# A change to a kernel

A Trainium2 kernel in raw Bass. Each change is traced through the code before it is run; then its result is given, and at the end why.

## The inputs

From the reference program:

~~~python
kernel_name = 'mk_perceiver_d4_seqx_r8_5e0c7f'
~~~

The reference program's inputs, by name, type and shape:

~~~text
x: float32 [128, 32, 128]
ctx_2048: float32 [128, 257, 256]
mask_BxS2_if0: int32 [128, 257]
L0_xattn_W_in: float32 [128, 128]
L0_xattn_b_in: float32 [128]
L0_xattn_g_res: float32 [128]
L0_xattn_g_init: float32 [256]
L0_attn_Wq: float32 [128, 128]
L0_attn_Wk: float32 [128, 32]
L0_attn_Wv: float32 [128, 32]
L0_attn_Wo: float32 [128, 128]
L0_ffn_w_q: float32 [128, 2048]
L0_ffn_bn_gamma: float32 [2048]
L0_ffn_bn_beta: float32 [2048]
L0_ffn_keys: float32 [8, 32, 2, 128]
L0_ffn_down_embed: float32 [1024, 128]
L0_ffn_up_embed: float32 [1024, 128]
L1_xattn_w_qkv: float32 [384, 128]
L1_xattn_w_proj: float32 [128, 128]
L1_xattn_b_proj: float32 [128]
L1_attn_W_in: float32 [128, 512]
L1_attn_conv_w: float32 [256, 1, 4]
L1_attn_W_x: float32 [256, 32]
L1_attn_W_dt: float32 [16, 256]
L1_attn_b_dt: float32 [256]
L1_attn_W_Bp: float32 [16, 256]
L1_attn_D_param: float32 [256]
L1_attn_W_out: float32 [256, 128]
L1_ffn_W_fc: float32 [512, 128]
L1_ffn_ln_w: float32 [512]
L1_ffn_ln_b: float32 [512]
L1_ffn_W_proj: float32 [128, 512]
L2_xattn_Wq: float32 [128, 1024]
L2_xattn_Wkv: float32 [256, 2048]
L2_xattn_null_kv: float32 [2, 64]
L2_xattn_Wout: float32 [1024, 128]
L2_xattn_ln_scale: float32 [128]
L2_xattn_ln_bias: float32 [128]
L2_attn_Wq: float32 [128, 128]
L2_attn_bq: float32 [128]
L2_attn_Wk: float32 [128, 128]
L2_attn_bk: float32 [128]
L2_attn_Wv: float32 [128, 128]
L2_attn_bv: float32 [128]
L2_attn_temperature: float32 [16, 1, 1]
L2_ffn_w1: float32 [512, 128]
L2_ffn_b1: float32 [512]
L2_ffn_w2: float32 [128, 512]
L2_ffn_b2: float32 [128]
L3_xattn_W_in: float32 [128, 128]
L3_xattn_b_in: float32 [128]
L3_xattn_g_res: float32 [128]
L3_xattn_g_init: float32 [256]
L3_attn_Wf: float32 [128, 1, 1]
L3_attn_Wi: float32 [128, 1, 1]
L3_attn_Wh: float32 [128, 1, 1]
L3_ffn_W_lin: float32 [128, 128]
L3_ffn_b_lin: float32 [128]
L3_ffn_gate_w: float32 [8, 128]
L3_ffn_left: float32 [8, 128, 4]
L3_ffn_right: float32 [8, 4, 128]
~~~

## The kernel

This version passes the check below. Parts that the changes do not touch are left out, as marked.

~~~python
from contextlib import ExitStack
import concourse.bass as bass
import numpy as np
from concourse import mybir
F32 = mybir.dt.float32
BF16 = mybir.dt.bfloat16
I32 = mybir.dt.int32
U32 = mybir.dt.uint32
ALU = mybir.AluOpType
ACT = mybir.ActivationFunctionType
X = mybir.AxisListType.X
XY = mybir.AxisListType.XY
ds = bass.ds
B, SEQ, D = 128, 32, 128
CTX, CD = 257, 256
P = 128
BT = P // SEQ
TILES = B * SEQ // P
HEADS = 16
G = 4
# ... lines 21 to 41 left out
    scale = 1.0 / np.sqrt(hd)
# ... lines 43 to 49 left out
    return np.concatenate([c[n].astype(np.float32) for n in CONST_WIDTHS], axis=1)
class Core:
    def __init__(self, nc, dram, ctx):
        self.nc, self.dram, self.sems = nc, dram, []
# ... lines 54 to 58 left out
        self.eps = ctx.enter_context(nc.sbuf_tensor("eps", [P, 1], F32))
        self.half = ctx.enter_context(nc.sbuf_tensor("minus_half", [P, 1], F32))
        self.psum = ctx.enter_context(nc.psum_tensor("psum", [P, 8, 512], F32))
    def c(self, name):
        return self.const[:, CONST_AT[name]:CONST_AT[name] + CONST_WIDTHS[name]]
    def sem(self, name):
        handle = self.nc.alloc_semaphore(name=name)
        self.sems.append(handle)
        return handle
# ... lines 68 to 72 left out
    def __init__(self, core, stage, name, S, bank, transposed=True, rms=False, pack=1):
        nc = core.nc
        self.core, self.nc, self.S, self.bank, self.rms, self.pack = core, nc, S, bank, rms, pack
        sb = lambda n, w: stage.enter_context(nc.sbuf_tensor(f"{name}_front_{n}_sb", [P, S, w], F32))
# ... lines 77 to 79 left out
            self.xnT = sb("xnT", P)
        self.moments, self.rstd_done, self.normed, self.turned, self.xnT_done = (
            core.sem(f"{name}_front_{n}") for n in ("moments", "rstd_done", "normed", "turned", "xnT_done"))
    def streams(self, only):
        return range(self.S) if only is None else range(only, only + 1)
    def dve_moments(self, dve, n, only=None):
# ... lines 86 to 91 left out
    def pool_rstd(self, pool, n, only=None):
        streams = self.streams(only)
        lo, hi, count = streams[0], streams[-1] + 1, len(streams)
# ... lines 95 to 97 left out
        eps, half = spread_s(self.core.eps), spread_s(self.core.half)
# ... lines 99 to 107 left out
    def dve_normalise(self, dve, n, only=None):
# ... lines 109 to 112 left out
    def pe_transpose(self, pe, n, only=None):
# ... lines 114 to 117 left out
    def act_copy(self, act, n, only=None):
# ... lines 119 to 134 left out
    nc, dram = core.nc, core.dram
    LOADS = 4
    with ExitStack() as st:
        sb = lambda n, shape, dt=F32: st.enter_context(nc.sbuf_tensor(f"start_{n}", shape, dt))
# ... lines 139 to 251 left out
    nc, dram = core.nc, core.dram
    S, PACK = 8, 4
    with ExitStack() as st:
        sb = lambda n, shape, dt=F32: st.enter_context(nc.sbuf_tensor(f"{name}_{n}", shape, dt))
# ... lines 256 to 262 left out
        front = Front(core, st, name, S, lambda s: core.psum[:, s // PACK, s % PACK * P:s % PACK * P + P], rms=True,
                      pack=PACK)
        out = lambda u: core.psum[:, 2 + u, :].rearrange("p (s d) -> p s d", d=D)
        w_in, w_done, copied, patch_done, x_b_done, out_done, added = (core.sem(f"{name}_{n}") for n in (
            "w_in", "w_done", "copied", "patch_done", "x_b_done", "out_done", "added"))
# ... lines 268 to 338 left out
    nc, dram = core.nc, core.dram
    S = 4
    with ExitStack() as st:
        sb = lambda n, shape, dt=F32: st.enter_context(nc.sbuf_tensor(f"{name}_{n}", shape, dt))
# ... lines 343 to 351 left out
        prob = sb("prob", [P, S, HEADS, SEQ])
# ... lines 353 to 358 left out
        front = Front(core, st, name, S, bank_a)
# ... lines 360 to 500 left out
def product_key_experts(core, name):
    nc, dram = core.nc, core.dram
    H, K, TOP, KG = 8, 32, 8, 16
    E = K * K
    with ExitStack() as outer:
        keep = lambda n, shape, dt=F32: outer.enter_context(nc.sbuf_tensor(f"{name}_{n}", shape, dt))
# ... lines 507 to 512 left out
        S, RING = 2, 4
        sb = keep
# ... lines 515 to 517 left out
        best = sb("best", [P, S, H, TOP])
# ... lines 519 to 521 left out
        bias = sb("bias", [P, S, H])
        sums = sb("sums", [P, RING, K, K])
        prob = sb("prob", [P, RING, E])
        weight = sb("weight", [P, E])
        value = sb("value", [P, S, E])
# ... lines 527 to 532 stand in the diff
             "simmed", "sims_ready", "valued", "gelued", "cut", "exped", "inverted", "shared", "biased", "summed", "probs", "used",
             "kept", "mixed", "out_done"))
        block = outer.enter_context(nc.Block())
        def over_tiles(eng, phase):
            phase(0, 0, False, True)
            with eng.Fori(0, TILES // 2 - 1) as it:
                phase(1 + 2 * it, 1, True, True)
                phase(2 + 2 * it, 0, True, True)
            phase(TILES - 1, 1, True, False)
        @block.gpsimd
        def _(pool):
            def phase(t, s, before, after):
# ... lines 545 to 551 stand in the diff
                    if after and h == 0:
# ... lines 553 to 556 left out
        def _(act):
            def shift_exp(t):
                act.wait_ge(cut, t + 1)
                nc.scalar.activation(shift[:, :, :], shift[:, :, :], ACT.Exp).then_inc(exped, 1)
            def gelu(t, s):
                act.wait_ge(valued, t + 1)
                nc.scalar.activation(value[:, s, :], pair(2 * s), ACT.Gelu_apprx_tanh).then_inc(gelued, 1)
            def phase(t, s, before, after):
# ... lines 565 to 576 stand in the diff
                        front.act_copy(act, t + s, only=1 - s)
                if after:
# ... lines 579 to 585 left out
        def _(dve):
# ... lines 587 to 614 left out
            def weigh(t, s):
                dve.wait_ge(gelued, t + 1)
                dve.wait_ge(used, (t + 1) * H + RING)
                nc.vector.tensor_tensor(weight[:, :], pair(2 * s), value[:, s, :], ALU.mult).then_inc(mixed, 1)
            def phase(t, s, before, after):
                o = 1 - s
# ... lines 621 to 630 stand in the diff
                        front.dve_normalise(dve, t + s, only=o)
                    if after and h == 3:
# ... lines 633 to 656 left out
        def _(pe):
# ... lines 658 to 670 left out
            def phase(t, s, before, after):
                o = 1 - s
# ... lines 673 to 681 stand in the diff
                    last.then_inc(used, 1)
                    if after and h == 1:
# ... lines 684 to 686 left out
                    if before and h == 3:
                        output(t - 1)
                    if after and h == 4:
# ... lines 690 to 696 stand in the diff
            over_tiles(pe, phase)
            output(TILES - 1)
def query_keys(core, name, w_sim, b_sim, down, up, experts_in):
    nc, dram = core.nc, core.dram
    S, KG, K = 4, 16, 32
    TOKENS = B * SEQ
    with ExitStack() as st:
        sb = lambda n, shape, dt=F32: st.enter_context(nc.sbuf_tensor(f"{name}_keys_{n}", shape, dt))
# ... lines 705 to 719 left out
        front = Front(core, st, f"{name}1", S, None, transposed=False)
# ... lines 721 to 809 left out
def context_attention(core, name):
    nc, dram = core.nc, core.dram
    KEYS = CTX + SEQ
    scale = 8 ** -0.5
    with ExitStack() as outer:
# ... lines 815 to 828 stand in the diff
        nmax = keep("nmax", [P, 2, G])
        total = keep("total", [P, 2, G])
# ... lines 831 to 833 left out
        endT = keep("endT", [P, 2, 2, P])
# ... lines 835 to 837 left out
        scores = lambda g: core.psum[:, g, 0:KEYS]
        turned_bank = lambda k: core.psum[:, 4 + k, :].rearrange("p (g w) -> p g w", g=G)
        turned_end = core.psum[:, 6, 0:2 * P].rearrange("p (s w) -> p s w", s=2)
        mix = lambda g: core.psum[32 * g:32 * g + 32, 7, 0:P]
# ... lines 842 to 847 stand in the diff
             "copied0", "copied1", "end_copied", "mixed", "joined", "out_done"))
        block = outer.enter_context(nc.Block())
        def over_tiles(eng, tile):
            tile(0, False, False)
            with eng.Fori(1, TILES - 1) as t:
                tile(t, True, False)
            tile(TILES - 1, True, True)
# ... lines 855 to 859 left out
        def _(sp):
            def load_k(t, b):
                sp.dma_start(k_all[:, b, 0:CTX],
                             dram["ctx_T"][ds(t * BT + b, 1), 0:D, :].rearrange("a c m -> (a c) m")).then_inc(k_in[b], 16)
# ... lines 864 to 886 stand in the diff
                pool.wait_ge(scored, t * BT + b - BT + 1 + BT)
# ... lines 888 to 890 left out
                nc.gpsimd.tensor_copy(k_all[:, b, CTX:KEYS], kT[:, ds(t, 1), cols]).then_inc(prepared, 1)
# ... lines 892 to 900 left out
            def tile(t, before, last):
                for b in range(BT):
                    spread_inverse(t, b)
                    if ahead(t, b, last, 2):
                        prepare(*ahead(t, b, last, 2))
# ... lines 906 to 918 left out
            def tile(t, before, last):
                for b in range(BT):
                    if ahead(t, b, last, 1):
                        exps(*ahead(t, b, last, 1))
                    act.wait_ge(turned0, t * BT + b + 1)
                    nc.scalar.copy(probT[:, b % 2, 0, :, :], turned_bank(0)).then_inc(copied0, 1)
                    act.wait_ge(turned_tail, t * BT + b + 1)
                    nc.scalar.copy(endT[:, b % 2, :, :], turned_end).then_inc(end_copied, 1)
# ... lines 927 to 950 left out
            def tile(t, before, last):
                for b in range(BT):
                    invert(t, b)
                    if ahead(t, b, last, 1):
                        maxes(*ahead(t, b, last, 1))
                    dve.wait_ge(turned1, t * BT + b + 1)
                    nc.vector.tensor_copy(probT[:, b % 2, 1, :, :], turned_bank(1)).then_inc(copied1, 1)
                    if b:
                        join(t, b - 1, before)
                    elif before:
                        join(t - 1, BT - 1, before)
# ... lines 962 to 967 left out
        def _(pe):
# ... lines 969 to 990 left out
            def project(t):
                nc.tensor.matmul(OUT, attnT[:, :], w_proj[:, :], start=True, stop=False)
                nc.tensor.matmul(OUT, core.ones[0:1, :], b_proj[:, :], start=False, stop=True).then_inc(out_done, 1)
            def mix_values(t, b, before):
                n = t * BT + b
                pe.wait_ge(joined, n)
                if b == 0 and before:
                    project(t - 1)
# ... lines 999 to 1005 stand in the diff
                for k in range(2):
                    for g in range(G):
# ... lines 1008 to 1014 stand in the diff
                for b in range(BT):
                    pe.wait_ge(exped, t * BT + b + 1)
                    if ahead(t, b, last, 1):
                        score(*ahead(t, b, last, 1))
                    turn(t, b)
                    if b:
                        mix_values(t, b - 1, before)
                    elif before:
                        mix_values(t - 1, BT - 1, before)
            pe.sem_inc(scored, BT)
            pe.sem_inc(spread_out, 2)
            pe.sem_inc(mixed, 2)
            for done in (copied0, copied1, end_copied):
                pe.sem_inc(done, 1)
            pe.wait_ge(w_in, 48)
            score(0, 0)
            over_tiles(pe, tile)
# ... lines 1032 to 1042 stand in the diff
        @block.sync
# ... lines 1044 to 1049 stand in the diff
                front.pool_rstd(pool, it * S)
        tiles = lambda t: t.rearrange("p (t w) -> p t w", w=P)
        @block.scalar
        def _(act):
            with act.Fori(0, TILES // S) as it:
                front.act_copy(act, it * S)
                for u in range(U):
                    act.wait_ge(made, it * U + u + 1)
                    nc.scalar.activation(qT[:, ds(it * S + 4 * u, 4), :], tiles(core.psum[:, 2 + u, :]), ACT.Copy,
                                         scale=scale).then_inc(q_done, 1)
# ... lines 1060 to 1084 left out
def gated_scan(core, name):
    nc, dram = core.nc, core.dram
    V, W, C, N = 2, 4, 2, 512
    S = V * W
    R = 16
    with ExitStack() as st:
        sb = lambda n, shape, dt=F32: st.enter_context(nc.sbuf_tensor(f"{name}_{n}", shape, dt))
        w_in = sb("w_in", [D, 2 * C, P])
# ... lines 1093 to 1110 left out
        front = Front(core, st, name, S, lambda s: bank(s // W, 0)[:, s % W * P:(s % W + 1) * P], transposed=False)
        xnT = sb("xnT", [D, V, N])
# ... lines 1113 to 1259 left out
def ternary_ffn(core, name):
    nc, dram = core.nc, core.dram
    S, H = 4, 512
    C = H // P
    with ExitStack() as st:
        sb = lambda n, shape, dt=F32: st.enter_context(nc.sbuf_tensor(f"{name}_{n}", shape, dt))
        w_fc = sb("w_fc", [D, H])
        w_proj = sb("w_proj", [P, C, D])
        ln_w = sb("ln_w", [P, C])
        ln_b = sb("ln_b", [P, C])
        row = sb("row", [1, D])
# ... lines 1271 to 1279 left out
        front = Front(core, st, name, S, bank_a)
# ... lines 1281 to 1391 left out
def wide_context_attention(core, name):
    with ExitStack() as outer:
        keep = lambda n, shape, dt=F32: outer.enter_context(core.nc.sbuf_tensor(f"{name}_{n}", shape, dt))
        m_h = keep("m_h", [D, HEADS, CD])
        u_h = keep("u_h", [P, 2, HEADS, D])
# ... lines 1397 to 1406 stand in the diff
    with ExitStack() as st:
        sb = lambda n, shape, dt=F32: st.enter_context(nc.sbuf_tensor(f"{name}_{n}", shape, dt))
        wq, wk, wv, wo = sb("wq", [F, HEADS, D]), sb("wk", [F, HEADS, CD]), sb("wv", [F, HEADS, CD]), sb("wo", [F, HEADS, D])
        null = sb("null", [F, 2])
        diag = sb("diag", [F, HEADS * HEADS])
        ctx_last = sb("ctx_last", [P, 2, B])
        rows = sb("rows", [B, HEADS, D])
        rows_made, rows_done, rows_out = (core.sem(f"{name}_{n}") for n in ("rows_made", "rows_done", "rows_out"))
        qk_in, vo_in, diag_done, m_made, m_out, u_made, u_out, null_made = (core.sem(f"{name}_{n}") for n in (
# ... lines 1416 to 1418 left out
        def _(sp):
# ... lines 1420 to 1422 left out
            for s in range(2):
                for g in range(2):
                    h = 8 * s + 4 * g
                    sp.dma_start(last_rows[:, g, s, :, :], rows[:, h:h + 4, :]).then_inc(rows_out, 16)
            sp.wait_ge(rows_out, 64)
        @block.scalar
        def _(act):
            load(act, [(wv[:, :, :], dram[f"{name}_WvT"]), (wo[:, :, :], dram[f"{name}_Wo"])], vo_in)
            for k in range(8):
                act.wait_ge(m_made, k + 1)
# ... lines 1433 to 1439 stand in the diff
            nc.vector.memset(diag[:, :], 0.0)
            dve.drain()
            dve.wait_ge(qk_in, 64)
            for s in range(2):
                for g in range(2):
                    first = (8 * s + 4 * g) * HEADS + 8 * g + 4 * s
# ... lines 1446 to 1456 left out
        def _(pe):
# ... lines 1458 to 1478 left out
            last.then_inc(null_made, 1)
            pe.wait_ge(u_out, 8)
            for k in range(4):
                for c in range(2):
                    last = nc.tensor.matmul(core.psum[:, 4 + k, :], ctx_last[:, c, :],
# ... lines 1484 to 1494 stand in the diff
            with pool.Fori(0, TILES // S) as it:
                front.pool_rstd(pool, it * S)
        @block.scalar
        def _(act):
            with act.Fori(0, TILES // S) as it:
                for u in range(U):
# ... lines 1501 to 1506 stand in the diff
                front.dve_moments(dve, it * S)
                dve.wait_ge(front.xnT_done, it * S + S)
                front.dve_normalise(dve, it * S)
        @block.tensor
        def _(pe):
            pe.sem_inc(front.xnT_done, S)
# ... lines 1513 to 1519 stand in the diff
    UNITS = 2 * BT
    TAIL = (BT + 1) * HEADS
    sb = lambda n, shape, dt=F32: st.enter_context(nc.sbuf_tensor(f"{name}_{n}", shape, dt))
# ... lines 1523 to 1530 stand in the diff
    total = sb("total", [P, 2, 2])
# ... lines 1532 to 1537 left out
    z_stats, z_mv, z_var = sb("z_stats", [P, 6]), sb("z_mv", [P, 2]), sb("z_var", [P, 2])
# ... lines 1539 to 1569 stand in the diff
        load(sp, [(ln_scale[:, :], dram[f"{name}_ln_scale"].to_broadcast([P, D])),
                  (ln_bias[:, :], dram[f"{name}_ln_bias"].to_broadcast([P, D])),
                  (tail_w[BT * HEADS:TAIL, :], v_null[:, :])], ln_in)
        def load_ctx(t, b):
            sp.wait_ge(mixed, t * UNITS + 2 * b + 2)
            seq = t * BT + b
            row = dram["ctx_2048"][ds(seq, 1), :, :].rearrange("a m c -> (a m) c")
            for dst, src in ((ctxT[:, b, :, :], dram["ctx_T"][ds(seq, 1), :, :].rearrange("a (k c) m -> c (a k) m", c=P)),
                             (ctx[:, b, :, :], row[0:2 * P, :].rearrange("(k m) c -> m k c", m=P))):
                sp.dma_start(dst, src).then_inc(ctx_in[b], 16)
        def send_tail(t):
            sp.wait_ge(out_done, t + 1)
            sp.dma_start(tail_w[0:BT * HEADS, :],
                         last_rows[ds(t * BT, BT), :, :, :, :].rearrange("b g s h e -> (b g s h) e")).then_inc(tail_in, 16)
            sp.wait_ge(lastT_done, (t + 1) * UNITS)
            for b in range(BT):
                sp.dma_start(tailT[b * HEADS:(b + 1) * HEADS, b * SEQ:(b + 1) * SEQ],
# ... lines 1587 to 1594 stand in the diff
                load_ctx(t + 1, b)
            send_tail(t)
            load_ctx(t + 1, BT - 1)
# ... lines 1598 to 1609 stand in the diff
            pool.drain()
            nc.gpsimd.tensor_tensor(z_var[:, 1:2], z_var[:, 0:1], core.half[:, :], ALU.pow)
            pool.drain()
            nc.gpsimd.tensor_scalar(z[:, :], z[:, :], z_mv[:, 0:1], z_var[:, 1:2], ALU.subtract, ALU.mult)
            pool.drain()
            nc.gpsimd.tensor_tensor(z[:, :], z[:, :], ln_scale[:, :], ALU.mult)
            pool.drain()
# ... lines 1617 to 1633 stand in the diff
            s = u % 2
            act.wait_ge(maxed, t * UNITS + u + 1)
            for g in range(2):
# ... lines 1637 to 1645 stand in the diff
                b, s = u // 2, u % 2
                act.wait_ge(turned, n + u + 1)
                if before and u == 0:
                    act.wait_ge(tail_in, t * 16 * TAIL_DMAS)
                nc.scalar.copy(lastT[:, s * G:(s + 1) * G, b, :],
# ... lines 1651 to 1662 stand in the diff
    @block.vector
    def _(dve):
        def q_copy(t, p, k):
# ... lines 1666 to 1673 stand in the diff
            s = u % 2
            dve.wait_ge(exped, t * UNITS + u + 1)
# ... lines 1676 to 1679 left out
            nc.vector.tensor_tensor(tail[:, s, :].rearrange("p (g k) -> p g k", g=2), prob[:, s, :, 2 * P:KEYS],
                                    total[:, s, :].rearrange("p (g k) -> p g k", k=1).to_broadcast([P, 2, 2]),
                                    ALU.mult).then_inc(scaled, 1)
        def tile(t, p, before, after):
            n = t * UNITS
            for u in range(UNITS):
                s = u % 2
                dve.wait_ge(turned, n + u + 1)
# ... lines 1688 to 1693 stand in the diff
                    dve.wait_ge(z_used, t)
                    dve.wait_ge(out_done, t + 1)
                    nc.vector.tensor_copy(z[:, :], OUT).then_inc(z_copied, 1)
                    dve.drain()
# ... lines 1698 to 1708 stand in the diff
        over_tiles(dve, tile)
# ... lines 1710 to 1716 left out
    @block.tensor
# ... lines 1718 to 1745 stand in the diff
                for h in range(HEADS):
                    nc.tensor.matmul(OUT, mixed_ctx[:, c, h, :], u_h[:, c, h, :], start=(c + h == 0), stop=False)
            pe.wait_ge(tail_in, (t + 1) * 16 * TAIL_DMAS)
            nc.tensor.matmul(OUT, tailT[:, :], tail_w[:, :], start=False, stop=True).then_inc(out_done, 1)
        def tile(t, p, before, after):
            n = t * UNITS
            for u in range(UNITS):
                b, s = u // 2, u % 2
                pe.wait_ge(scaled, n + u + 1)
                for g in range(2):
                    for k in range(2):
                        nc.tensor.transpose(TURNED[:, k * 2 * P + g * P:k * 2 * P + (g + 1) * P],
# ... lines 1758 to 1776 stand in the diff
                for c in range(2):
                    dst = MIX[:, c * 2 * P:(c + 1) * 2 * P]
                    for k in range(2):
                        last = nc.tensor.matmul(dst, ctx[:, b, k, c * P:(c + 1) * P], probT[:, s, k, :],
# ... lines 1781 to 1793 stand in the diff
        output(TILES - 1)
def folded_attention(core, name):
    nc, dram = core.nc, core.dram
    S = 4
    CH = S * BT
    with ExitStack() as st:
        sb = lambda n, shape, dt=F32: st.enter_context(nc.sbuf_tensor(f"{name}_{n}", shape, dt))
# ... lines 1801 to 1804 left out
        bias = sb("bias", [P, 3 * D])
# ... lines 1806 to 1808 left out
        rows = sb("rows", [P, 2, 3, CH, SEQ])
# ... lines 1810 to 1813 left out
        prob = sb("prob", [P, S, HEADS, SEQ])
# ... lines 1815 to 1820 left out
        front = Front(core, st, name, S, bank_a)
# ... lines 1822 to 1984 left out
def quantised_ffn(core, name):
    nc, dram = core.nc, core.dram
    S, H = 4, 512
# ... lines 1988 to 1990 left out
        sb = lambda n, shape, dt=F32: st.enter_context(nc.sbuf_tensor(f"{name}_{n}", shape, dt))
# ... lines 1992 to 2008 left out
        scale = sb("scale", [P, 2])
        q = sb("q", [P, S, H])
        qT = sb("qT", [P, S, C, P], BF16)
        bank_a = lambda s: core.psum[:, 2 * s, :]
        bank_b = lambda s: core.psum[:, 2 * s + 1, :]
        front = Front(core, st, name, S, bank_a, transposed=False)
# ... lines 2015 to 2171 left out
def min_gru(core, name):
    nc, dram = core.nc, core.dram
    S, U = 8, 2
    N = S // U * P
    with ExitStack() as st:
        sb = lambda n, shape, dt=F32: st.enter_context(nc.sbuf_tensor(f"{name}_{n}", shape, dt))
# ... lines 2178 to 2188 left out
        front = Front(core, st, name, S, bank, pack=4)
        unit = lambda u: front.xnT[:, u * 4:u * 4 + 4, :].rearrange("p s w -> p (s w)")
        (w_in, signed, softs, diffs, gates, states, out_done) = (core.sem(f"{name}_{n}") for n in (
            "w_in", "signed", "softs", "diffs", "gates", "states", "out_done"))
# ... lines 2193 to 2271 left out
def lora_experts(core, name):
    nc, dram = core.nc, core.dram
    S, E, R = 4, 8, 4
    with ExitStack() as st:
        sb = lambda n, shape, dt=F32: st.enter_context(nc.sbuf_tensor(f"{name}_{n}", shape, dt))
# ... lines 2277 to 2281 left out
        best = sb("best", [P, S, E])
# ... lines 2283 to 2290 left out
        front = Front(core, st, name, S, bank_a)
        (w_in, gated, shifted, exped, weighted, turned, narrowT_done, out_done) = (core.sem(f"{name}_{n}") for n in (
            "w_in", "gated", "shifted", "exped", "weighted", "turned", "narrowT_done", "out_done"))
# ... lines 2294 to 2393 left out
        core = Core(nc, dram, ctx)
# ... lines 2395 to 2414 left out
def layouts(v):
# ... lines 2416 to 2422 left out
    pair = np.arange(D) ^ 1
# ... lines 2424 to 2431 left out
    a["L0_ffn_gamma"] = v["L0_ffn_bn_gamma"].reshape(16, P).T
    a["L0_ffn_beta"] = v["L0_ffn_bn_beta"].reshape(16, P).T
# ... lines 2434 to 2440 stand in the diff
    a["L1_attn_W_in"] = v["L1_attn_W_in"].reshape(D, 4, P)
# ... lines 2442 to 2452 left out
    F = 64
# ... lines 2454 to 2481 left out
    dram = {k: nc.dram_tensor(f"{k}_dram", a.shape, mybir.dt.from_np(a.dtype), kind="ExternalInput").ap()
            for k, a in arrays.items()}
# ... lines 2484 to 2487 left out
~~~

## The check

Each version is built for the chip and then run in the instruction-level simulator with its race detector on. The run must end, and the outputs must be finite and agree with the reference within bounds. A version can fail by a data race, a semaphore race, a deadlock, NaN or inf, wrong values, a read of memory that it has not written, or a refusal by the build. The simulator fills memory that was never written with NaN and refuses most reads of bytes that still belong to an earlier tile. The race detector takes semaphore waits and drains, with what follows from them, as order. Queue order serves between TensorE's matmuls and transposes, except in the row-tile case below; on another engine it does not order a compute instruction's write after an earlier compute instruction's read, whatever the distance. It also counts as data races, when nothing orders them, two engines on one PSUM bank and 32-partition quadrant, reads included; two matmuls from different row tiles of one tiling mode into one bank and quadrant; and two Pool instructions in which different Q7 cores both read or both write the same 16 partitions, the cores being counted from each operand's start partition. A wait on an engine's compute instruction covers its earlier compute instructions. Most reads of SBUF or PSUM bytes last written under another tensor's name are refused, padding included.

## Change 1, to the kernel above

~~~diff
--- before.py
+++ after.py
@@ -527,6 +527,9 @@
         pair = lambda k: core.psum[:, k:k + 2, :].rearrange("p a w -> p (a w)")
         SIMS = core.psum[:, 6, :]
         OUT = core.psum[:, 7, P:P + D]
+        HALVES, HALF = 2, E // 2
+        raw_prob = lambda k: core.psum[:, 4 + k, :]
+        half = lambda t, k: t[:, k * HALF:(k + 1) * HALF]
         front = Front(core, outer, f"{name}2", S, lambda s: core.psum[:, 7, 0:P])
         (simmed, sims_ready, valued, gelued, cut, exped, inverted, shared, biased, summed, probs, used, kept, mixed,
          out_done) = (core.sem(f"{name}_{n}") for n in (
@@ -545,7 +548,7 @@
                 for h in range(H):
                     if h == 0:
                         pool.wait_ge(sims_ready, t + 1)
-                    pool.wait_ge(kept, t * H + h + 1)
+                    pool.wait_ge(kept, (t * H + h + 1) * HALVES)
                     sx = sims[:, s, h, :].rearrange("p (i j) -> p i j", j=1).to_broadcast([P, K, K])
                     sy = sims[:, s, H + h, :].rearrange("p (i j) -> p i j", i=1).to_broadcast([P, K, K])
                     nc.gpsimd.tensor_tensor(sums[:, h % RING, :, :], sx, sy, ALU.add).then_inc(summed, 1)
@@ -565,12 +568,14 @@
                 for h in range(H):
                     if h == 0:
                         act.wait_ge(biased, t + 1)
-                    act.wait_ge(used, t * H + h + 1)
                     act.wait_ge(summed, t * H + h + 1)
-                    nc.scalar.activation(prob[:, h % RING, :], sums[:, h % RING, :, :].rearrange("p i j -> p (i j)"),
-                                         ACT.Exp, bias=bias[:, s, h:h + 1]).then_inc(probs, 1)
+                    for k in range(HALVES):
+                        act.wait_ge(kept, (t * H + h - 1 + RING) * HALVES + k + 1)
+                        nc.scalar.activation(raw_prob(k), half(sums[:, h % RING, :, :].rearrange("p i j -> p (i j)"), k),
+                                             ACT.Exp, bias=bias[:, s, h:h + 1]).then_inc(probs, 1)
                     if h == 0:
                         act.wait_ge(inverted, t + 1)
+                    act.wait_ge(used, t * H + h + 1)
                     nc.scalar.activation(share[:, h % RING, :], core.c("ident"), ACT.Copy,
                                          scale=total[:, s, h:h + 1]).then_inc(shared, 1)
                     if after and h == 2:
@@ -621,10 +626,12 @@
                 if after:
                     front.dve_moments(dve, t + s, only=o)
                 for h in range(H):
-                    dve.wait_ge(probs, t * H + h + 1)
-                    nc.vector.scalar_tensor_tensor(
-                        prob[:, h % RING, :], sums[:, h % RING, :, :].rearrange("p i j -> p (i j)"),
-                        best[:, s, h, TOP - 1:TOP], prob[:, h % RING, :], ALU.is_ge, ALU.mult).then_inc(kept, 1)
+                    dve.wait_ge(used, t * H + h + 1)
+                    for k in range(HALVES):
+                        dve.wait_ge(probs, (t * H + h) * HALVES + k + 1)
+                        nc.vector.scalar_tensor_tensor(
+                            half(prob[:, h % RING, :], k), half(sums[:, h % RING, :, :].rearrange("p i j -> p (i j)"), k),
+                            best[:, s, h, TOP - 1:TOP], raw_prob(k), ALU.is_ge, ALU.mult).then_inc(kept, 1)
                     if before and h == 0:
                         weigh(t - 1, o)
                     if after and h == 1:
@@ -673,9 +680,10 @@
                 for h in range(H):
                     if h == 0:
                         pe.wait_ge(gelued, t + 1)
-                    pe.wait_ge(kept, t * H + h + 1 + RING)
                     pe.wait_ge(shared, t * H + h + 1)
                     for c in range(E // P):
+                        if c % 4 == 0:
+                            pe.wait_ge(kept, (t * H + h + RING) * HALVES + c // 4 + 1)
                         last = nc.tensor.matmul(pair(2 * s)[:, c * P:(c + 1) * P], prob[:, h % RING, c * P:(c + 1) * P],
                                                 share[:, h % RING, :], start=(h == 0 and c % 4 == 0),
                                                 stop=(h == H - 1 and c % 4 == 3))
@@ -690,7 +698,7 @@
                         values(t + 1, o)
             pe.wait_ge(experts_in, 32)
             pe.sem_inc(used, RING)
-            pe.sem_inc(kept, RING)
+            pe.sem_inc(kept, RING * HALVES)
             front.pe_transpose(pe, 0, only=0)
             sim(0, 0)
             values(0, 0)
@@ -815,14 +823,14 @@
         keep = lambda n, shape, dt=F32: outer.enter_context(nc.sbuf_tensor(f"{name}_{n}", shape, dt))
         qT = keep("qT", [P, TILES, P])
         kT = keep("kT", [P, TILES, P])
-        v = keep("v", [P, TILES, D])
+        v_rows = nc.dram_tensor(f"{name}_v_rows", (B, SEQ, D), F32).ap()
         w_proj = keep("w_proj", [D, D])
         b_proj = keep("b_proj", [1, D])
-        w_in = core.sem(f"{name}_w_in")
-        own_qkv(core, name, qT, kT, v, scale, w_in, w_proj, b_proj)
+        w_in, v_sent = core.sem(f"{name}_w_in"), core.sem(f"{name}_v_sent")
+        own_qkv(core, name, qT, kT, v_rows, v_sent, scale, w_in, w_proj, b_proj)
         k_all = keep("k_all", [P, BT, KEYS])
         v_all = keep("v_all", [P, BT, 2, D])
-        v_end = keep("v_end", [P, BT, 2, 2, 32])
+        v_end = keep("v_end", [P, 2, BT, 2, 32])
         q_bd = keep("q_bd", [P, 2, G, SEQ])
         prob = keep("prob", [P, 2, G, KEYS])
         end = keep("end", [P, 2, G, 64])
@@ -842,6 +850,7 @@
         MIX, SHARE, OUT = core.psum[:, 7, 0:P], core.psum[:, 7, P:P + SEQ], core.psum[:, 7, 2 * P:3 * P]
         k_in = [core.sem(f"{name}_k_in{b}") for b in range(BT)]
         v_in = [core.sem(f"{name}_v_in{b}") for b in range(BT)]
+        ends_in = [core.sem(f"{name}_ends_in{pair}") for pair in range(BT // 2)]
         (zeroed, prepared, scored, maxed, exped, ended, inverted, spread_out, turned0, turned1, turned_tail, copied0, copied1,
          end_copied, mixed, joined, out_done) = (core.sem(f"{name}_{n}") for n in (
              "zeroed", "prepared", "scored", "maxed", "exped", "ended", "inverted", "spread_out", "turned0", "turned1", "turned_tail",
@@ -864,23 +873,30 @@
             def load_v(t, b):
                 row = dram["ctx_2048"][ds(t * BT + b, 1), :, :].rearrange("a m c -> (a m) c")
                 sp.dma_start(v_all[:, b, 0:2, :], row[0:2 * P, D:2 * D].rearrange("(k m) c -> m k c", m=P)).then_inc(v_in[b], 16)
+            def load_ends(t, pair):
+                b = 2 * pair
                 for g in range(2):
-                    by_half = lambda rows: rows.rearrange("p (s g j) -> p s g j", s=2, g=2)[:, :, g, :]
-                    sp.dma_start(v_end[64 * g:64 * g + 1, b, :, g, :], by_half(row[2 * P:CTX, D:2 * D])).then_inc(v_in[b], 16)
-                    sp.dma_start(v_end[64 * g + 1:64 * g + 1 + SEQ, b, :, g, :],
-                                 by_half(v[b * SEQ:(b + 1) * SEQ, ds(t, 1), :].rearrange("p a w -> p (a w)"))).then_inc(
-                                     v_in[b], 16)
+                    last = dram["ctx_2048"][ds(t * BT + b, 2), 2 * P:CTX, D:2 * D].rearrange("b m (s g j) -> m b s g j", s=2, g=2)
+                    sp.dma_start(v_end[64 * g:64 * g + 1, g, b:b + 2, :, :], last[:, :, :, g, :]).then_inc(ends_in[pair], 16)
+                    own = v_rows[ds(t * BT + b, 2), :, 64 * g:64 * g + 64].rearrange("b n w -> n b w")
+                    sp.dma_start(v_end[64 * g + 1:64 * g + 1 + SEQ, g, b:b + 2, :, :].rearrange("n b s j -> n b (s j)"),
+                                 own).then_inc(ends_in[pair], 16)
             for b in range(BT):
                 load_k(0, b)
             sp.wait_ge(zeroed, 1)
             for b in range(BT):
                 load_v(0, b)
+            sp.wait_ge(v_sent, 16 * (TILES // 4))
+            for pair in range(BT // 2):
+                load_ends(0, pair)
             with sp.Fori(0, TILES - 1) as t:
                 for b in range(BT):
                     sp.wait_ge(scored, t * BT + b + 1 + BT)
                     load_k(t + 1, b)
                     sp.wait_ge(mixed, t * BT + b + 1 + 2)
                     load_v(t + 1, b)
+                    if b % 2:
+                        load_ends(t + 1, b // 2)
         @block.gpsimd
         def _(pool):
             def prepare(t, b):
@@ -999,7 +1015,8 @@
                 pe.wait_ge(spread_out, n + 1 + 2)
                 nc.tensor.matmul(SHARE, inv_bd[:, b % 2, :, :, :].rearrange("p g h d -> p (g h d)"), core.c("sel"),
                                  start=True, stop=True)
-                pe.wait_ge(v_in[b], (t + 1) * 16 * 5)
+                pe.wait_ge(v_in[b], (t + 1) * 16)
+                pe.wait_ge(ends_in[b // 2], (t + 1) * 16 * 4)
                 pe.wait_ge(copied1, n + 2)
                 pe.wait_ge(copied0, n + 2)
                 pe.wait_ge(end_copied, n + 2)
@@ -1008,7 +1025,7 @@
                         nc.tensor.matmul(mix(g), v_all[:, b, k, 32 * g:32 * g + 32], probT[:, b % 2, k, g, :],
                                          start=(k == 0), stop=False)
                 for g in range(G):
-                    ins = nc.tensor.matmul(mix(g), v_end[:, b, g // 2, g % 2, :], endT[:, b % 2, g // 2, :],
+                    ins = nc.tensor.matmul(mix(g), v_end[:, g % 2, b, g // 2, :], endT[:, b % 2, g // 2, :],
                                            start=False, stop=True)
                 ins.then_inc(mixed, 1)
             def tile(t, before, last):
@@ -1032,11 +1049,12 @@
             mix_values(TILES - 1, BT - 1, True)
             pe.wait_ge(joined, TILES * BT)
             project(TILES - 1)
-def own_qkv(core, name, qT, kT, v, scale, w_in, w_proj, b_proj):
+def own_qkv(core, name, qT, kT, v_rows, v_sent, scale, w_in, w_proj, b_proj):
     nc, dram = core.nc, core.dram
     S, U = 8, 2
     with ExitStack() as st:
         w = st.enter_context(nc.sbuf_tensor(f"{name}_w", [D, 3 * D], F32))
+        v = st.enter_context(nc.sbuf_tensor(f"{name}_v", [P, TILES, D], F32))
         front = Front(core, st, name, S, lambda s: core.psum[:, s // 4, s % 4 * P:s % 4 * P + P], pack=4)
         made, q_done, kv_done = (core.sem(f"{name}_own_{n}") for n in ("made", "q_done", "kv_done"))
         block = st.enter_context(nc.Block())
@@ -1044,6 +1062,10 @@
         def _(sp):
             load(sp, [(w[:, :], dram[f"{name}_w_qkv_T"]), (w_proj[:, :], dram[f"{name}_w_proj_T"]),
                       (b_proj[:, :], dram[f"{name}_b_proj"])], w_in)
+            for k in range(TILES // 4):
+                sp.wait_ge(kv_done, k + 1)
+                sp.dma_start(v_rows.rearrange("(t b) n w -> (b n) t w", b=BT)[:, 4 * k:4 * k + 4, :],
+                             v[:, 4 * k:4 * k + 4, :]).then_inc(v_sent, 16)
         @block.gpsimd
         def _(pool):
             with pool.Fori(0, TILES // S) as it:
@@ -1397,10 +1419,11 @@
         w_null = keep("w_null", [D, HEADS])
         v_null = keep("v_null", [HEADS, D])
         xnT = keep("xnT", [D, TILES, P])
+        null_tok = keep("null_tok", [P, TILES, G, 4])
         last_rows = core.nc.dram_tensor(f"{name}_last_rows", (B, 2, 2, G, D), F32).ap()
         fold_weights(core, name, m_h, u_h, w_null, v_null, last_rows)
-        transposed_tokens(core, name, xnT)
-        wide_attention(core, name, outer, m_h, u_h, w_null, v_null, last_rows, xnT)
+        transposed_tokens(core, name, xnT, w_null, null_tok)
+        wide_attention(core, name, outer, m_h, u_h, v_null, last_rows, xnT, null_tok)
 def fold_weights(core, name, m_h, u_h, w_null, v_null, last_rows):
     nc, dram = core.nc, core.dram
     F = 64
@@ -1433,7 +1456,8 @@
                 nc.scalar.activation(m_h[:, 2 * k:2 * k + 2, :], core.psum[:, k, :].rearrange("p (h c) -> p h c", h=2),
                                      ACT.Copy, scale=F ** -0.5).then_inc(m_out, 1)
             act.wait_ge(null_made, 1)
-            nc.scalar.activation(w_null[:, :], core.psum[:, 0, 0:HEADS], ACT.Copy, scale=F ** -0.5)
+            nc.scalar.activation(w_null[:, :].rearrange("p (j c) -> p c j", j=G),
+                                 core.psum[:, 0, 0:HEADS].rearrange("p (c j) -> p c j", j=G), ACT.Copy, scale=F ** -0.5)
             nc.scalar.copy(v_null[:, :], core.psum[0:HEADS, 0, P:2 * P])
         @block.vector
         def _(dve):
@@ -1484,11 +1508,13 @@
                                             u_h[:, c, 4 * k:4 * k + 4, :].rearrange("p h e -> p (h e)"),
                                             start=(c == 0), stop=(c == 1))
                 last.then_inc(rows_made, 1)
-def transposed_tokens(core, name, xnT):
+def transposed_tokens(core, name, xnT, w_null, null_tok):
     nc = core.nc
     S, U = 8, 2
     with ExitStack() as st:
         front = Front(core, st, name, S, lambda s: core.psum[:, s // 4, s % 4 * P:s % 4 * P + P], transposed=False, pack=4)
+        null_made = core.sem(f"{name}_null_tok_made")
+        NULL = core.psum[:, 2, :]
         block = st.enter_context(nc.Block())
         @block.gpsimd
         def _(pool):
@@ -1501,6 +1527,8 @@
                     act.wait_ge(front.turned, it * S + 4 * u + 4)
                     nc.scalar.copy(xnT[:, ds(it * S + 4 * u, 4), :],
                                    core.psum[:, u, :].rearrange("p (s w) -> p s w", w=P)).then_inc(front.xnT_done, 4)
+            act.wait_ge(null_made, 1)
+            nc.scalar.copy(null_tok[:, :, :, :], NULL.rearrange("p (t j c) -> p t j c", t=TILES, j=G))
         @block.vector
         def _(dve):
             with dve.Fori(0, TILES // S) as it:
@@ -1513,7 +1541,11 @@
             with pe.Fori(0, TILES // S) as it:
                 pe.wait_ge(front.xnT_done, it * S + S)
                 front.pe_transpose(pe, it * S)
-def wide_attention(core, name, st, m_h, u_h, w_null, v_null, last_rows, xnT):
+            pe.wait_ge(front.xnT_done, TILES + S)
+            for t in range(TILES):
+                last = nc.tensor.matmul(NULL[:, t * HEADS:(t + 1) * HEADS], xnT[:, t, :], w_null[:, :], start=True, stop=True)
+            last.then_inc(null_made, 1)
+def wide_attention(core, name, st, m_h, u_h, v_null, last_rows, xnT, null_tok):
     nc, dram = core.nc, core.dram
     KEYS = CTX + 1
     LN2_EPS = 1e-6
@@ -1523,8 +1555,7 @@
     ctxT = sb("ctxT", [P, BT, 2, CTX])
     ctx = sb("ctx", [P, BT, 2, CD])
     q_ctx = sb("q_ctx", [P, 2, 2, BT, HEADS, SEQ])
-    null = sb("null_scores", [HEADS, 2, P])
-    null_bd = sb("null_bd", [HEADS, 2, G, SEQ])
+    null_all = sb("null_all", [P, TILES, BT, 4])
     prob = sb("prob", [P, 2, 2, KEYS])
     tail = sb("tail", [P, 2, 4])
     nmax = sb("nmax", [P, 2, 2])
@@ -1539,31 +1570,35 @@
     z_eps = sb("z_eps", [P, 1])
     ln_scale, ln_bias = sb("ln_scale", [P, D]), sb("ln_bias", [P, D])
     scores = lambda s: core.psum[:, 2 * s:2 * s + 2, 0:KEYS]
-    null_pair = lambda s: core.psum[:, 2 * s + 1, KEYS:KEYS + 2]
     TURNED, MIX, Q = core.psum[:, 4, :], core.psum[:, 5, :], core.psum[:, 6, :]
     OUT = core.psum[:, 7, 0:D]
     TURNED_TAIL = core.psum[0:4, 7, P:2 * P]
-    NULL = core.psum[0:HEADS, 7, 2 * P:3 * P]
     ctx_in = [core.sem(f"{name}_ctx_in{b}") for b in range(BT)]
-    (ln_in, zeroed, q_made, q_out, null_made, null_out, null_ready, scored, maxed, exped, scaled, turned, probT_done,
+    (ln_in, zeroed, q_made, q_out, null_first, null_rest, scored, maxed, exped, scaled, turned, probT_done,
      lastT_done, mixed, mix_out, tail_in, out_done, z_copied, z_done, z_used) = (core.sem(f"{name}_{n}") for n in (
-         "ln_in", "zeroed", "q_made", "q_out", "null_q_made", "null_q_out", "null_ready", "scored", "maxed", "exped",
+         "ln_in", "zeroed", "q_made", "q_out", "null_first", "null_rest", "scored", "maxed", "exped",
          "scaled", "turned", "probT_done", "lastT_done", "mixed", "mix_out", "tail_in", "out_done", "z_copied",
          "z_done", "z_used"))
     block = st.enter_context(nc.Block())
-    Q_STEPS = {0: (0, 1), 1: (2, 3), 2: (4,), 3: (5,), 4: (6,), 5: (7,)}
-    NULL_STEP = 3
+    Q_EARLY = 2
     TAIL_DMAS = BT + 2
+    NULL_DMAS = G * BT
     def over_tiles(eng, tile):
-        tile(0, 0, False, True)
-        with eng.Fori(0, TILES // 2 - 1) as it:
-            tile(1 + 2 * it, 1, True, True)
-            tile(2 + 2 * it, 0, True, True)
-        tile(TILES - 1, 1, True, False)
+        tile(0, 0, False, 2)
+        with eng.Fori(0, TILES // 2 - 2) as it:
+            tile(1 + 2 * it, 1, True, 2)
+            tile(2 + 2 * it, 0, True, 2)
+        tile(TILES - 3, 1, True, 2)
+        tile(TILES - 2, 0, True, 1)
+        tile(TILES - 1, 1, True, 0)
+    def q_step(t, u, p, after):
+        if u >= UNITS - Q_EARLY:
+            return (t + 2, u - (UNITS - Q_EARLY), p) if after == 2 else None
+        return (t + 1, u + Q_EARLY, 1 - p) if after else None
     def ahead(t, u, after, by):
         return (t, u + by) if u + by < UNITS else (t + 1, u + by - UNITS) if after else None
     def q_bank(p, k):
-        c, j = k // 4, k % 4
+        c, j = k % 2, k // 2
         return q_ctx[:, p, c, :, 4 * j:4 * j + 4, :], Q.rearrange("p (h b n) -> p b h n", h=4, b=BT)
     @block.sync
     def _(sp):
@@ -1587,8 +1622,16 @@
                              lastT[0:4:2, :, b, :]).then_inc(tail_in, 16)
             sp.dma_start(tailT[BT * HEADS:TAIL, :],
                          lastT[1:4:2, :, :, :]).then_inc(tail_in, 16)
-        for b in range(BT):
+        def load_null(first, count, done):
+            for j in range(G):
+                for b in range(BT):
+                    sp.dma_start(null_all[j * SEQ:(j + 1) * SEQ, first:first + count, b, :],
+                                 null_tok[b * SEQ:(b + 1) * SEQ, first:first + count, j, :]).then_inc(done, 16)
+        load_ctx(0, 0)
+        load_null(0, 1, null_first)
+        for b in range(1, BT):
             load_ctx(0, b)
+        load_null(1, TILES - 1, null_rest)
         sp.wait_ge(zeroed, 1)
         with sp.Fori(0, TILES - 1) as t:
             for b in range(BT - 1):
@@ -1598,12 +1641,6 @@
         send_tail(TILES - 1)
     @block.gpsimd
     def _(pool):
-        def spread_null(t, p, b):
-            pool.wait_ge(null_out, t + 1)
-            pool.wait_ge(scored, t * UNITS + 2 * b + 2)
-            a = null[:, p:p + 1, b * SEQ:(b + 1) * SEQ].to_broadcast([HEADS, G, SEQ])
-            m = core.c("mod4")[0:HEADS, :].rearrange("p (h n) -> p h n", n=1).to_broadcast([HEADS, G, SEQ])
-            nc.gpsimd.tensor_tensor(null_bd[:, b % 2, :, :], a, m, ALU.mult).then_inc(null_ready, 1)
         def add_normalised(t):
             pool.wait_ge(z_done, t + 1)
             nc.gpsimd.tensor_tensor(z_var[:, 0:1], z_mv[:, 1:2], z_eps[:, :], ALU.add)
@@ -1617,17 +1654,12 @@
             nc.gpsimd.tensor_tensor(z[:, :], z[:, :], ln_bias[:, :], ALU.add)
             pool.drain()
             nc.gpsimd.tensor_tensor(core.x[:, ds(t, 1), :], core.x[:, ds(t, 1), :], z[:, :], ALU.add).then_inc(z_used, 1)
-        def tile(t, p, before, after):
-            for b in range(BT):
-                spread_null(t, p, b)
-                if before and b == 2:
-                    add_normalised(t - 1)
         nc.gpsimd.memset(z_eps[:, :], LN2_EPS)
         nc.gpsimd.memset(tailT[:, :], 0.0).then_inc(zeroed, 1)
         pool.drain()
         pool.wait_ge(ln_in, 48)
-        over_tiles(pool, tile)
-        add_normalised(TILES - 1)
+        with pool.Fori(0, TILES) as t:
+            add_normalised(t)
     @block.scalar
     def _(act):
         def exps(t, u):
@@ -1637,9 +1669,6 @@
                 ins = nc.scalar.activation(prob[:, s, g, :], scores(s)[:, g, :], ACT.Exp,
                                            bias=nmax[:, s, g:g + 1], accum_out=total[:, s, g:g + 1])
             ins.then_inc(exped, 1)
-        def null_scores(t, p):
-            act.wait_ge(null_made, t + 1)
-            nc.scalar.copy(null[:, p, :], NULL).then_inc(null_out, 1)
         def tile(t, p, before, after):
             n = t * UNITS
             for u in range(UNITS):
@@ -1651,12 +1680,9 @@
                                TURNED_TAIL.rearrange("p (h n) -> p h n", h=G)).then_inc(lastT_done, 1)
                 if ahead(t, u, after, 2):
                     exps(*ahead(t, u, after, 2))
-                if after and u == NULL_STEP:
-                    null_scores(t + 1, 1 - p)
                 act.wait_ge(mixed, n + u + 1 + UNITS)
                 nc.scalar.copy(mixed_ctx[:, :, 8 * s:8 * s + 8, b * SEQ:(b + 1) * SEQ],
                                MIX.rearrange("p (c h n) -> p c h n", c=2, h=8)).then_inc(mix_out, 1)
-        null_scores(0, 0)
         exps(0, 0)
         exps(0, 1)
         over_tiles(act, tile)
@@ -1666,8 +1692,9 @@
             dve.wait_ge(q_made, t * 8 + k + 1)
             nc.vector.tensor_copy(*q_bank(p, k)).then_inc(q_out, 1)
         def maxes(t, u):
-            dve.wait_ge(scored, t * UNITS + u + 4 + 1)
-            nc.vector.tensor_copy(scores(u % 2)[:, :, CTX:KEYS], null_pair(u % 2).rearrange("p (g k) -> p g k", k=1))
+            dve.wait_ge(scored, t * UNITS + u + 1)
+            nc.vector.tensor_copy(scores(u % 2)[:, :, CTX:KEYS],
+                                  null_all[:, ds(t, 1), u // 2, 2 * (u % 2):2 * (u % 2) + 2].rearrange("p a g -> p g a"))
             dve.drain()
             nc.vector.tensor_reduce(nmax[:, u % 2, :], scores(u % 2), X, ALU.max, negate=True).then_inc(maxed, 1)
         def scales(t, u):
@@ -1688,6 +1715,8 @@
                 nc.vector.tensor_copy(probT[:, s, :, :], TURNED.rearrange("p (k w) -> p k w", k=2)).then_inc(probT_done, 1)
                 if ahead(t, u, after, 1):
                     scales(*ahead(t, u, after, 1))
+                if not before and u == UNITS - 2:
+                    dve.wait_ge(null_rest, 16 * NULL_DMAS)
                 if ahead(t, u, after, 2):
                     maxes(*ahead(t, u, after, 2))
                 if before and u == 0:
@@ -1698,11 +1727,14 @@
                     nc.vector.bn_stats(z_stats[:, :], z[:, :])
                     dve.drain()
                     nc.vector.bn_aggr(z_mv[:, :], z_stats[:, :]).then_inc(z_done, 1)
-                if after:
-                    for k in Q_STEPS.get(u, ()):
-                        q_copy(t + 1, 1 - p, k)
+                if q_step(t, u, p, after):
+                    q_t, q_k, q_p = q_step(t, u, p, after)
+                    q_copy(q_t, q_p, q_k)
         for k in range(8):
             q_copy(0, 0, k)
+        for k in range(Q_EARLY):
+            q_copy(1, 1, k)
+        dve.wait_ge(null_first, 16 * NULL_DMAS)
         maxes(0, 0)
         maxes(0, 1)
         scales(0, 0)
@@ -1718,28 +1750,27 @@
     def _(pe):
         tokens = lambda t: xnT[:, ds(t, 1), :].rearrange("p a w -> p (a w)")
         def q_part(t, k):
-            c, j = k // 4, k % 4
+            c, j = k % 2, k // 2
             pe.wait_ge(q_out, t * 8 + k + 1)
             for i in range(4):
                 last = nc.tensor.matmul(Q[:, i * P:(i + 1) * P], m_h[:, 4 * j + i, c * P:(c + 1) * P], tokens(t),
                                         start=True, stop=True)
             last.then_inc(q_made, 1)
-        def null_part(t):
-            nc.tensor.matmul(NULL, w_null[:, :], tokens(t), start=True, stop=True).then_inc(null_made, 1)
         def score(t, u, p):
             b, s = u // 2, u % 2
             if s == 0:
                 pe.wait_ge(ctx_in[b], (t + 1) * 16 * 2)
-                pe.wait_ge(null_ready, t * BT + b + 1)
             if u == 0:
-                pe.wait_ge(q_out, t * 8 + 9)
+                pe.wait_ge(q_out, t * 8 + 1 + 4)
+            if u == 1:
+                pe.wait_ge(q_out, t * 8 + 1 + 8)
             for g in range(2):
                 h = 8 * s + 4 * g
                 for c in range(2):
-                    nc.tensor.matmul(scores(s)[:, g, 0:CTX], q_ctx[:, p, c, b, h:h + 4, :].rearrange("p h n -> p (h n)"),
-                                     ctxT[:, b, c, :], start=(c == 0), stop=(c == 1))
-            nc.tensor.matmul(null_pair(s), null_bd[:, b % 2, :, :].rearrange("p h n -> p (h n)"),
-                             core.c("quad")[0:HEADS, 2 * s:2 * s + 2], start=True, stop=True).then_inc(scored, 1)
+                    last = nc.tensor.matmul(scores(s)[:, g, 0:CTX],
+                                            q_ctx[:, p, c, b, h:h + 4, :].rearrange("p h n -> p (h n)"),
+                                            ctxT[:, b, c, :], start=(c == 0), stop=(c == 1))
+            last.then_inc(scored, 1)
         def output(t):
             pe.wait_ge(mix_out, (t + 1) * UNITS)
             for c in range(2):
@@ -1758,19 +1789,14 @@
                                             prob[:, s, g, k * P:(k + 1) * P], core.c("ident"))
                 if before and u == 1:
                     pe.wait_ge(z_copied, t)
-                if after and u == NULL_STEP + 1:
-                    pe.wait_ge(null_out, t + 2)
                 nc.tensor.transpose(TURNED_TAIL, tail[:, s, :], core.c("ident")).then_inc(turned, 1)
                 if ahead(t, u, after, 2):
                     score(*ahead(t, u, after, 2), p if u + 2 < UNITS else 1 - p)
                 pe.wait_ge(lastT_done, n + u + 1)
                 if before and u == 0:
                     output(t - 1)
-                if after:
-                    for k in Q_STEPS.get(u, ()):
-                        q_part(t + 1, k)
-                    if u == NULL_STEP:
-                        null_part(t + 1)
+                if q_step(t, u, p, after):
+                    q_part(*q_step(t, u, p, after)[:2])
                 pe.wait_ge(probT_done, n + u + 1)
                 if u or before:
                     pe.wait_ge(mix_out, n + u)
@@ -1781,13 +1807,13 @@
                                                 start=(k == 0), stop=(k == 1))
                 last.then_inc(mixed, 1)
         pe.sem_inc(mixed, UNITS)
-        pe.sem_inc(scored, 4)
         pe.sem_inc(q_out, 1)
         pe.sem_inc(out_done, 1)
         pe.sem_inc(z_used, 1)
-        null_part(0)
         for k in range(8):
             q_part(0, k)
+        for k in range(Q_EARLY):
+            q_part(1, k)
         score(0, 0, 0)
         score(0, 1, 0)
         over_tiles(pe, tile)
@@ -2434,7 +2460,8 @@
     a["L0_ffn_down_T"] = v["L0_ffn_down_embed"].T
     a["L0_ffn_up"] = v["L0_ffn_up_embed"].reshape(8, P, D).transpose(1, 0, 2)
     a["ctx_T"] = v["ctx_2048"].transpose(0, 2, 1)
-    a["L1_xattn_w_qkv_T"] = v["L1_xattn_w_qkv"].T
+    qk_rows, v_by_half = np.split(v["L1_xattn_w_qkv"], [2 * D])
+    a["L1_xattn_w_qkv_T"] = np.concatenate([qk_rows, v_by_half.reshape(2, 2, 32, D).transpose(1, 0, 2, 3).reshape(D, D)]).T
     a["L1_xattn_w_proj_T"] = v["L1_xattn_w_proj"].T
     a["L1_xattn_b_proj"] = v["L1_xattn_b_proj"].reshape(1, D)
     halves = lambda t: t.reshape(2, P, -1).transpose(1, 0, 2)
~~~

### Trace

1. Hunks in order.
- Experts: `raw_prob` takes PSUM banks 4 and 5. Exp output moves there in halves, `kept` and `probs` count halves, and the `used` waits move.
- Context attention: `v` leaves the kept SBUF set, DRAM `v_rows` and `v_sent` appear, `v_end` is reshaped, and `ends_in` is split from `v_in`.
- `own_qkv`: `v` becomes a stage-local SBUF tensor, sent out by eight DMAs.
- Wide attention: `w_null` is permuted, `null_tok` is made in bank 2, and `null_all` is filled by DMAs. `null_bd` is gone, the q schedule is spread out, `scored` loses its 4, and Pool gets a plain loop.
- `layouts`: the v rows of the qkv weight are permuted.

2. Expert counts, with n = t*8+h. `kept` starts at RING*HALVES = 8, and half k of head n brings it to 8+2n+k+1. ACT waits `(n-1+4)*2+k+1`, exactly half k of head n-1. At n=0 that is 7 and 8, met by the initial 8. At n=5, k=1 it is 18, and DVE's half 1 of head 4 gives 8+8+2 = 18. Pool waits 2(n+1), so n=4 needs 10, which is head 0 complete. PE waits 2(n+4)+1 at c=0 and +2 at c=4. At n=255 these are 519 and 520, and DVE ends at 8+512 = 520. All agree.

3. Can two increments of `kept` race? DVE's first needs `probs` ≥ 1, ACT's first needs `kept` ≥ 7, and only `pe.sem_inc(kept, RING * HALVES)` can supply that. The order is fixed. The prob slot is guarded by `dve.wait_ge(used, t * H + h + 1)`: at n=4 it needs 5, the initial 4 plus head 0. ACT keeps the same wait ahead of `share`.

4. Banks 4 and 5: the printed accumulators use `pair(2 * s)`, banks 0 to 3, with SIMS in 6 and OUT in 7. ACT writes bank 4+k only after DVE read it. The DVE instruction has one PSUM input (`raw_prob`) and one SBUF tensor, both legal, and ACT writes F32. Could ACT's shorter lead deadlock? ACT's exp of head n now needs DVE's head n-1. The printed `weigh(t - 1, o)` at h=0 waits for the previous tile's PE work, whose share and kept values are already issued. DVE lines 633 to 656 are left out, so a wait there cannot be checked.

5. Layout of v. The weight permutation makes own-v columns run (g, s, j), so `64 * g:64 * g + 64` holds both s of one g. Destination `v_end[..., g, b:b+2, :, :]` matches the matmul's `v_end[:, g % 2, b, g // 2, :]`. Context rows stay unpermuted and are sliced by g: [1,2,2,32] on both sides. `v_rows` viewed `(t b) n w -> (b n) t w` has mergeable b,n strides (4096 = 32*128), and sequence t*4+b matches the token tiles.

6. Counts. `load_ends` issues 4 DMAs per pair, and PE waits `(t + 1) * 16 * 4`. The reload follows `mixed` ≥ t*4+b+3 at odd b, the initial 2 plus n+1, so both b of the pair are consumed. `v_sent` reaches 16*8 = 128 and SP waits for that before reading `v_rows`. The kv_done increments are left out. One per four-tile unit would fit.

7. Who protects SBUF `v` while it is being sent? `v = st.enter_context(nc.sbuf_tensor(f"{name}_v", ...))` lives in the inner ExitStack. SP issues `sp.dma_start(v_rows..., v[:, 4 * k:4 * k + 4, :]).then_inc(v_sent, 16)` and its function ends with no wait on `v_sent`. The stack then closes and `v`'s bytes are released. Nothing printed in that block depends on those DMAs completing.

8. Which bytes are reused? Relative to the stage base, `w` takes 3*128*4 = 1536 bytes and `v` takes 32*128*4 = 16384, so `v` covers 1536 to 17920. After the exit `k_all` is allocated: 4*289*4 = 4624 bytes, 0 to 4624 if it takes the released base. It overlaps tiles 0 to 6 of `v`. `v_all` (4096 bytes) reaches about 8720 and `v_end` (2048) about 10768, both inside the old `v`.

9. First writers of those bytes: SP runs `for b in range(BT): load_k(0, b)`, then waits `zeroed`, then `load_v(0, b)`. Only afterwards comes `sp.wait_ge(v_sent, 16 * (TILES // 4))`. So `load_k` writes `k_all` with no wait covering the outgoing reads of `v`. Could sharing the SP queue order them? The Trainium skill's DMA page says DMAs through one engine are not ordered for a dependent access, nothing orders the 16 engines, and the completion semaphore is the ordering available. A block-end barrier orders engines that issued, while the transfer's completion shows in its semaphore. By contrast `fold_weights` ends its SP function with `sp.wait_ge(rows_out, 64)`. In the base, `v` was kept for the whole outer scope, so this hazard is new.

10. Null path. The permuted `w_null` column j*4+c holds head 4c+j, and `null_all` partition j*32+n selects c=2s+g, which matches h=8s+4g+j. `xnT_done` reaches 8+32 = 40, the PE wait. The 32*16 = 512 columns fit bank 2, each column group written once. `null_first` and `null_rest` reach 16*16 = 256. Tile 0 uses the first, and the rest is awaited at u=6, just before `maxes(1,0)`. Source and destination of the DVE copy are both [P,2,1].

11. Q schedule. Tile t makes t+1's k=2..7 at u=0..5 and t+2's k=0,1 at u=6,7. Tile 29 finishes by starting 31, tile 30 has `after`=1 and completes it, tile 31 makes none. The loop covers 1 to 28. Overwrites of heads 0..3 at u=6 follow `maxes(t,6)` at u=4, which waited for that score. Score u=0 needs 8t+5, i.e. k=0..3, and u=1 needs 8t+9. `q_part(t, k)` waits for the previous copy out of bank 6. `maxes` waits n+1, consistent with the removed 4. Score banks are rewritten only after `scaled`, hence after `exped`.

12. Pool's loop keeps its `z_done` wait and drains before each dependent op; z_var's last read is followed by a drain. The removed null waits guarded removed buffers only.

13. Weighing: arithmetic and counters close. The open place is the send of stage-local `v`: its bytes pass to `k_all` and `v_all` before any wait on `v_sent`, so the forecast is an unordered DMA read against a DMA write. The remaining doubt is whether leaving the block, whose end is not printed, also covers outstanding DMAs.

Verdict before the run: it fails with a data race (chance of passing: 35 in 100).

### Result

The version failed with a data race.

~~~text
RaceCondition: Single-core race (core 0)
WRITE(L1_xattn_v_end) without proper synchronization with prior op READ(L1_xattn_v) that updates L1_xattn_v_sent to 64, but this WRITE only waited on L1_xattn_v_sent >= 0 since its last clear or decrement (16 increments before that are not counted). The prior op is SDMA packets on HWDGE queue of SP (qSPDynamicHW) engines 0,1,2,3,4,5,6,7,8,9,10,11,12,13,14,15 (#153 on engine 0).
Prior Instruction I-3211 :  SP DMACopy wait:S[L1_xattn_own_kv_done]>=4 out=[dt.float32@L1_xattn_v_rows_set+196608:[[128, 128], [16384, 4], [1, 128]]] in=[dt.float32@L1_xattn_v_set+1536:[[4096, 128], [128, 4], [1, 128]]] queue=qSPDynamicHW mode=Copy oob_is_err=True cce_op=AluOpType.bypass single_packet=False ant_dge_precooked=True  update:S[L1_xattn_v_sent]+=16
Current Instruction I-3633 :  PL Memset out=[dt.float32@L1_xattn_v_end_set:[[512, 128], [1, 512]]] mode=Const constant=0  update:S[L1_xattn_zeroed]++1
~~~

## Trying a fix

Steps 7 to 9 found this fault: I-3211 is the send of `v` at k=3 (`v_sent` to 64). The unordered writer reported is Pool's I-3633, the `v_end` memset, so a repair must hold every engine until `v_sent` reaches 128, before `own_qkv` releases `v`.

~~~diff
--- before.py
+++ after.py
@@ -1067,4 +1067,5 @@
                 sp.dma_start(v_rows.rearrange("(t b) n w -> (b n) t w", b=BT)[:, 4 * k:4 * k + 4, :],
                              v[:, 4 * k:4 * k + 4, :]).then_inc(v_sent, 16)
+            sp.wait_ge(v_sent, 16 * (TILES // 4))
         @block.gpsimd
         def _(pool):
~~~

SP now leaves the block only after all eight sends reach 128, so the block's end carries that order to Pool's memset and to `load_k`, as `sp.wait_ge(rows_out, 64)` does in `fold_weights`. The later wait on 128 stays true. No deadlock arises if `kv_done` reaches 8, which the sends need already. The main risk is a second fault in wide attention, which the run may not have reached; its printed counts close. Chance of passing: 87 in 100.

The patched version passed the check.

The pass confirms that a wait for all eight sends before the block ends removes the race, and no second fault showed; the patched version was not run on a chip. It cures the fault and keeps the move of `v` to DRAM, but gives up any overlap of the last sends with the next stage's start. "must hold every engine" is too strong: at most the later writers of the released bytes have to wait, so a wait for 128 ahead of each engine's first write into them, the memset and `load_k` among those writes, is another place. The left-out lines may hold more such writers: `q_bd`, allocated after `v_end`, also lies inside the old `v`.

## Why change 1 failed

A write into the released bytes of an SBUF tensor must be ordered after every DMA read of them. For an engine's write, such as this memset, after a DMA on SP's queue, that takes a wait from which the DMA's completion follows, and leaving the block does not count as one. The rule comes from the message; the Trainium skill's DMA page supports it, since only the full completion increment shows that a transfer is done. On a chip the memset could put zeros into the rows sent to `v_rows`, depending on timing (not run). Before the change, `v = keep("v", [P, TILES, D])` protected these bytes.

The trace in hindsight. Steps 7 and 8 decided it: released `v`, no wait, and `v_end` inside its old bytes.

Step 9 is false in "First writers of those bytes: SP runs": the reported writer is Pool's memset of `v_end`, and no printed line places it after `load_k`. Step 13 repeats the error: its forecast is a race against a DMA write, where the reported write is the memset. Step 9 also leans on the DMA page too hard for `load_k`: within one queue of one engine, a later packet's write comes after an earlier packet's read. Nothing is ordered across engines, so that pair is less certain, and the message does not name it.

The numbers of steps 2, 6, 10 and 11 recount correctly. Step 8 assumed that the released base is reused, which the message bears out. Step 13's doubt about the block end is settled for the checker: it does not cover these DMAs. Step 4 left unseen DVE lines open; the patched version passes with them unchanged.

To carry over. When a change moves an SBUF tensor into an inner scope and sends it out by DMA, check that the DMA's completion semaphore is awaited before the scope ends, or ahead of every later write of those bytes, memsets on other engines included.
